# A change to a kernel

A Trainium2 kernel in raw Bass. Each change is traced through the code before it is run; then its result is given, and at the end why.

## The inputs

The reference program's inputs, by name, type and shape:

~~~text
x: float32 [8, 256, 128]
cond_1024: float32 [8, 128]
mask_BxS_ik0: int32 [8, 256]
L0_cond_norm_w: float32 [128]
L0_cond_scale_w: float32 [128, 128]
L0_cond_scale_b: float32 [128]
L0_cond_shift_w: float32 [128, 128]
L0_cond_shift_b: float32 [128]
L0_cond_qkv_w: float32 [384, 128]
L0_cond_proj_w: float32 [128, 128]
L0_cond_proj_b: float32 [128]
L0_cond_mlp_w1: float32 [1024, 128]
L0_cond_mlp_b1: float32 [1024]
L0_cond_mlp_w2: float32 [128, 512]
L0_cond_mlp_b2: float32 [128]
~~~

## The kernel

This version passes the check below. Lines that stand in the diff are not repeated here, as marked.

~~~python
from contextlib import ExitStack
import concourse.bass as bass
from concourse import mybir
F32 = mybir.dt.float32
BF16 = mybir.dt.bfloat16
I32 = mybir.dt.int32
U32 = mybir.dt.uint32
ALU = mybir.AluOpType
ACT = mybir.ActivationFunctionType
AX = mybir.AxisListType
C = 128
B, N = 8, 256
TOK = B * N
H, D = 16, 8
MLP = 4 * C
G = H // 2
CH = 512
NC = TOK // CH
BC = CH // N
KT = N // 128
VW = D + 1
EPS = 1e-6
MASKED = -float(2 ** 100)
ONES_BF16 = 0x3F803F80
RUNS = [(0, 3), (3 * D, 2), (5 * D, 1)]
ROW_MASK = 6 * D
# ... lines 27 to 32 stand in the diff
    return 2 * u + (max(u, 1) - 1) // 4
def turn_item(k):
    return min(2 * (4 * k + 5), 2 * UNITS) + k
# ... lines 36 to 42 stand in the diff
            return ctx.enter_context(nc.sbuf_tensor(name, shape, dt))
        def sem(name):
            return ctx.enter_context(nc.semaphore(name))
        x_sb = sb("x_sb", [C, TOK])
        c_sb = sb("c_sb", [C, B])
        vec = sb("vec", [C, NVEC])
        mask_sb = sb("mask_sb", [B, N], I32)
        scale_w = sb("scale_w", [C, C])
        shift_w = sb("shift_w", [C, C])
# ... lines 52 to 96 stand in the diff
        s_x = [sem(f"s_x{c}") for c in range(NC)]
        s_wa = sem("s_wa")
        s_wb = sem("s_wb")
        s_const = sem("s_const")
        s_fill = sem("s_fill")
        s_sig = sem("s_sig")
        s_cond = sem("s_cond")
        s_small = sem("s_small")
        s_tab = sem("s_tab")
        s_sq = sem("s_sq")
        s_ss = sem("s_ss")
        s_rs = sem("s_rs")
        s_inv = sem("s_inv")
# ... lines 110 to 123 stand in the diff
        s_mp = sem("s_mp")
        s_mr = [sem(f"s_mr{i}") for i in range(2)]
        s_b = sem("s_b")
        s_e = sem("s_e")
        s_pv = sem("s_pv")
        s_od = sem("s_od")
        s_ow = [sem(f"s_ow{i}") for i in range(2)]
        s_or = [sem(f"s_or{c}") for c in range(NC)]
        s_on = sem("s_on")
        s_proj = sem("s_proj")
        s_y = sem("s_y")
        s_sq2 = sem("s_sq2")
        s_ss2 = sem("s_ss2")
        s_rs2 = sem("s_rs2")
        s_xn2 = sem("s_xn2")
        s_h2 = sem("s_h2")
        s_w1 = sem("s_w1")
        s_th = sem("s_th")
        s_silu = sem("s_silu")
        s_gated = sem("s_gated")
        s_w2 = sem("s_w2")
        s_out = sem("s_out")
        s_store = sem("s_store")
        block = ctx.enter_context(nc.Block())
        def stack_row(par, r):
# ... lines 149 to 219 stand in the diff
            sp.wait_ge(s_store, 16 * NC)
        @block.gpsimd
        def _(pool):
            nc.gpsimd.memset(mean_w[:, :], 1.0 / C).then_inc(s_const, 1)
            nc.gpsimd.memset(ident[:, :], 0.0).then_inc(s_const, 1)
            nc.gpsimd.memset(eye8[:, :], 0.0).then_inc(s_const, 1)
            pool.wait_ge(s_const, 3)
            nc.gpsimd.affine_select(out=eye8[:, :], in_=eye8[:, :], compare_op=ALU.not_equal, fill=1.0, base=0,
                                    pattern=[[-1, B]], channel_multiplier=1).then_inc(s_const, 1)
            nc.gpsimd.affine_select(out=ident[:, :], in_=ident[:, :], compare_op=ALU.not_equal, fill=1.0, base=0,
                                    pattern=[[-1, C]], channel_multiplier=1).then_inc(s_const, 1)
# ... lines 231 to 267 stand in the diff
            pe.wait_ge(s_cond, 2)
            nc.tensor.matmul(bank[:, 0, 0:B], scale_w[:, :], cond[:, :], start=True, stop=True)
            nc.tensor.matmul(bank[:, 1, 0:B], shift_w[:, :], cond[:, :], start=True, stop=True).then_inc(s_small, 1)
            pe.wait_ge(s_const, 6)
            pe.wait_ge(s_tab, 5)
            nc.tensor.matmul(bank[:, 2, 0:B], ones[:, :], any_diag[:, :], start=True, stop=True).then_inc(s_small, 1)
            def mean_square(c):
                pe.wait_ge(s_sq, c + 1)
                if c >= 2:
# ... lines 277 to 290 stand in the diff
                    pe.wait_ge(s_v_out, c)
                for t in range(CH // C):
                    mm = nc.tensor.matmul(bank[:, 7, t * C:(t + 1) * C], h[:, c % 2, t * C:(t + 1) * C],
                                          qkv_w[:, 2 * C:3 * C], start=True, stop=True)
# ... lines 295 to 309 stand in the diff
                n = turn_item(k)
                pe.wait_ge(s_ad, n - 1)
# ... lines 312 to 330 stand in the diff
                b, g = divmod(2 * q, G)
                k = q // 2
                pe.wait_ge(s_e, 2 * q + 2)
                if q == 0:
                    pe.wait_ge(s_zero, 1)
                if q % 2 == 0 and k >= 2:
                    pe.wait_ge(s_od, k - 1)
                for t in range(KT):
                    for j in range(4):
                        mm = nc.tensor.matmul(bank[32 * j:32 * j + VW, 6 + k % 2, (q % 2) * N:(q % 2 + 1) * N],
                                              v_all[:, b, t, 2 * g + j, :],
# ... lines 342 to 348 stand in the diff
            pe.wait_ge(s_const, 8)
            pe.wait_ge(s_v_out, NC)
            for u in range(UNITS):
                if u + G < UNITS:
                    query_scores(u + G)
                if u % 4 == 0 and u < UNITS - 4:
                    turn_maxima(u // 4 + 1)
# ... lines 356 to 395 stand in the diff
                act.wait_ge(s_x[c], 16)
                if c >= 2:
                    act.wait_ge(s_ss, c - 1)
                nc.scalar.activation(sq[:, c % 2, :], x_sb[:, c * CH:(c + 1) * CH], ACT.Square).then_inc(s_sq, 1)
            def power(t, exponent, s, n):
                nc.scalar.activation(t, t, ACT.Ln).then_inc(s, 1)
                act.wait_ge(s, n)
# ... lines 403 to 474 stand in the diff
            dve.wait_ge(s_tab, 3)
            nc.vector.tensor_reduce(out=any_valid[:, :], in_=valid[:, :], axis=AX.X, op=ALU.max).then_inc(s_tab, 1)
            dve.wait_ge(s_tab, 4)
            nc.vector.reciprocal(sig[:, :], sig[:, :]).then_inc(s_cond, 1)
            dve.wait_ge(s_cond, 1)
            nc.vector.tensor_tensor(cond[:, :], c_sb[:, :], sig[:, :], ALU.mult).then_inc(s_cond, 1)
            dve.wait_ge(s_const, 5)
            nc.vector.tensor_scalar(any_diag[:, :], eye8[:, :], any_valid[:, :], None, ALU.mult).then_inc(s_tab, 1)
            nc.vector.tensor_scalar(valid[:, :], valid[:, :], 1.0, -MASKED, ALU.subtract, ALU.mult).then_inc(s_cond, 1)
# ... lines 484 to 490 stand in the diff
                                    ALU.add, ALU.add).then_inc(s_tab, 1)
            dve.wait_ge(s_tab, 9)
            nc.vector.tensor_scalar(gain[:, :], gain[:, :], 0.1, 10.0, ALU.max, ALU.min).then_inc(s_tab, 1)
            dve.wait_ge(s_tab, 10)
            nc.vector.tensor_scalar(gain[:, :], gain[:, :], vec[:, V_NORM:V_NORM + 1], None, ALU.mult).then_inc(s_tab, 1)
# ... lines 496 to 502 stand in the diff
                for i in range(BC):
                    b = BC * c + i
                    if c >= 2:
# ... lines 506 to 540 stand in the diff
                    dve.wait_ge(s_mp, 2 * (k - 1))
# ... lines 542 to 577 stand in the diff
            def add_out(c):
                dve.wait_ge(s_w2, c + 1)
# ... lines 580 to 595 stand in the diff
def kernel(x, cond_1024, mask_BxS_ik0, L0_cond_norm_w, L0_cond_scale_w, L0_cond_scale_b, L0_cond_shift_w,
           L0_cond_shift_b, L0_cond_qkv_w, L0_cond_proj_w, L0_cond_proj_b, L0_cond_mlp_w1, L0_cond_mlp_b1,
           L0_cond_mlp_w2, L0_cond_mlp_b2):
    import numpy as np
    import concourse.bacc as bacc
    from concourse.bass_utils import run_bass_kernel_spmd
    def turned(a):
# ... lines 603 to 609 stand in the diff
        "mask": np.ascontiguousarray(mask_BxS_ik0),
        "vecs": turned(np.concatenate(vectors, axis=0)),
        "scale_wt": turned(L0_cond_scale_w),
        "shift_wt": turned(L0_cond_shift_w),
        "qkv_wt": turned(L0_cond_qkv_w),
        "proj_wt": turned(L0_cond_proj_w),
        "w1_t": turned(L0_cond_mlp_w1),
        "w2_t": np.ascontiguousarray(w2),
    }
    nc = bacc.Bacc("TRN2", target_bir_lowering=False, num_devices=1)
    args = [nc.dram_tensor(name, a.shape, mybir.dt.from_np(a.dtype), kind="ExternalInput").ap()
            for name, a in arrays.items()]
    out_t = nc.dram_tensor("out_t", (C, TOK), F32, kind="ExternalOutput").ap()
    build(nc, *args, out_t)
    result = run_bass_kernel_spmd(nc, [arrays], core_ids=[0]).results[0]["out_t"]
    return np.ascontiguousarray(result.T).reshape(B, N, C)
~~~

## The check

Each version is built for the chip and then run in the instruction-level simulator with its race detector on. The run must end, and the outputs must be finite and agree with the reference within bounds. A version can fail by a data race, a semaphore race, a deadlock, NaN or inf, wrong values, a read of memory that it has not written, or a refusal by the build. The simulator fills memory that was never written with NaN and refuses most reads of bytes that still belong to an earlier tile.

## Change 1, to the kernel above

~~~diff
--- before.py
+++ after.py
@@ -27,6 +27,8 @@
 ROW_MAX = ROW_MASK + 1
 HALVES = 2 * B
 UNITS = B * G
+MT = MLP // C
+LATE = 4
 V_NORM, V_SCALE_B, V_SHIFT_B, V_PROJ_B, V_B2, V_B1 = 0, 1, 2, 3, 4, 5
 NVEC = V_B1 + 2 * MLP // C
 def unit_item(u):
@@ -36,7 +38,7 @@
 def build(nc, x_t, c_t, mask, vecs, scale_wt, shift_wt, qkv_wt, proj_wt, w1_t, w2_t, out_t):
     q_parts = nc.dram_tensor("q_parts", [H, 3, D, TOK], BF16).ap()
     k_parts = nc.dram_tensor("k_parts", [H, 3, D, TOK], BF16).ap()
-    o_rows = nc.dram_tensor("o_rows", [B, H, VW, N], F32).ap()
+    o_rows = nc.dram_tensor("o_rows", [B, H, 32, N], F32).ap()
     ctx = ExitStack()
     with ctx:
         def sb(name, shape, dt=F32):
@@ -52,45 +54,44 @@
         qkv_w = sb("qkv_w", [C, 3 * C])
         proj_w = sb("proj_w", [C, C])
         w1 = sb("w1", [C, 2 * MLP])
-        w2 = sb("w2", [C, MLP // C, C])
+        w2 = sb("w2", [C, MT, C])
         mean_w = sb("mean_w", [C, C])
         ones = sb("ones", [B, C])
         ident = sb("ident", [C, C], BF16)
         eye8 = sb("eye8", [B, B])
-        ones_row = sb("ones_row", [1, G * N], BF16)
+        ones_row = sb("ones_row", [1, CH], BF16)
         sig = sb("sig", [C, B])
         cond = sb("cond", [C, B])
         gain = sb("gain", [C, B])
         shift = sb("shift", [C, B])
-        half_b1 = sb("half_b1", [C, MLP // C])
+        half_b1 = sb("half_b1", [C, MT])
         valid = sb("valid", [B, N])
         any_valid = sb("any_valid", [B, 1])
         any_diag = sb("any_diag", [B, B])
         mask_add = sb("mask_add", [B, N], BF16)
-        q_scale = sb("q_scale", [C, B])
+        any_all = sb("any_all", [C, B])
         sq = sb("sq", [C, 2, CH])
-        rs = sb("rs", [C, 2, CH])
+        rs = sb("rs", [C, NC, CH])
         xn = sb("xn", [C, 2, CH])
         h = sb("h", [C, 2, CH])
-        qk = sb("qk", [C, 2, 2, CH])
+        o_den = sb("o_den", [C, NC, CH])
         rest = sb("rest", [C, 2, 2, CH])
         parts = sb("parts", [C, 2, 2, 3, CH], BF16)
         v_all = sb("v_all", [C, B, KT, H, VW])
-        k_stack = sb("k_stack", [C, B, G, N], BF16)
-        q_stack = [sb(f"q_stack{p}", [C, B, G, N], BF16) for p in range(2)]
-        neg_max = sb("neg_max", [C, 2, G, KT])
-        max_parts = sb("max_parts", [C, 2, KT, 2, G], BF16)
+        k_stack = sb("k_stack", [C, NC, G, CH], BF16)
+        q_stack = [sb(f"q_stack{p}", [C, NC, G, CH], BF16) for p in range(2)]
+        neg_max = sb("neg_max", [C, 2, KT, 2, G // 2])
+        max_parts = sb("max_parts", [C, 2, KT, 2, 2, G // 2], BF16)
         max_rows = sb("max_rows", [2 * G, 2, N], BF16)
         p_exp = sb("p_exp", [C, 4, 2, KT, N])
         o_sb = sb("o_sb", [C, 2, CH])
         o_num = sb("o_num", [C, NC, CH])
-        o_den = qk.rearrange("p c i t -> p (c i) t")
         y = rest.rearrange("p c i t -> p (c i) t")
         sq2, rs2 = sq, parts.rearrange("p c i j t -> p (c i j t)").bitcast(F32)[:, 0:NC * CH].rearrange("p (c t) -> p c t", c=NC)
-        after_attention = p_exp.rearrange("p u r t q -> p (u r t q)").rearrange("p (s t) -> p s t", t=CH)
-        h2 = after_attention[:, 0:NC, :]
-        x1_half, th, silu = qk[:, 0, :, :], qk[:, 1, :, :], xn
-        gated = after_attention[:, NC:NC + 3, :]
+        free = k_stack[:, 0:NC - 1, :, :].rearrange("p c g t -> p (c g t)").bitcast(F32)\
+                                         .rearrange("p (s t) -> p s t", t=CH)
+        xn2 = h2 = free[:, 0:NC, :]
+        x1_half, th, gated, silu = free[:, 4:6, :], free[:, 6:8, :], free[:, 8:11, :], xn
         out_sb = o_num
         bank = ctx.enter_context(nc.psum_tensor("bank", [C, 8, CH], F32))
         s_in = sem("s_in")
@@ -110,14 +111,16 @@
         s_inv2 = sem("s_inv2")
         s_rec = sem("s_rec")
         s_xn = sem("s_xn")
+        s_mid = sem("s_mid")
         s_h = sem("s_h")
         s_qk = sem("s_qk")
         s_v = sem("s_v")
-        s_qk_out = sem("s_qk_out")
+        s_part0 = [sem("s_part0_q"), sem("s_part0_k")]
+        s_rest = [sem("s_rest_q"), sem("s_rest_k")]
         s_v_out = sem("s_v_out")
         s_split = [sem("s_split_q"), sem("s_split_k")]
         s_pw = [sem(f"s_pw{i}") for i in range(2)]
-        s_stack = [sem(f"s_stack{b}") for b in range(B)]
+        s_stack = [sem(f"s_stack{c}") for c in range(NC)]
         s_zero = sem("s_zero")
         s_a = sem("s_a")
         s_ad = sem("s_ad")
@@ -149,71 +152,54 @@
             return 64 * par + r
         @block.sync
         def _(sp):
+            sp.dma_start(x_sb[:, 0:CH], x_t[:, 0:CH]).then_inc(s_x[0], 16)
             sp.dma_start(c_sb[:, :], c_t).then_inc(s_in, 16)
             sp.dma_start(vec[:, :], vecs).then_inc(s_in, 16)
             sp.dma_start(mask_sb[:, :], mask).then_inc(s_in, 16)
-            sp.dma_start(x_sb[:, 0:CH], x_t[:, 0:CH]).then_inc(s_x[0], 16)
+            sp.dma_start(x_sb[:, CH:2 * CH], x_t[:, CH:2 * CH]).then_inc(s_x[1], 16)
             sp.dma_start(scale_w[:, :], scale_wt).then_inc(s_wa, 16)
             sp.dma_start(shift_w[:, :], shift_wt).then_inc(s_wa, 16)
             sp.dma_start(qkv_w[:, :], qkv_wt).then_inc(s_wa, 16)
-            for c in range(1, NC):
+            for c in range(2, NC):
                 sp.dma_start(x_sb[:, c * CH:(c + 1) * CH], x_t[:, c * CH:(c + 1) * CH]).then_inc(s_x[c], 16)
             sp.dma_start(proj_w[:, :], proj_wt).then_inc(s_wb, 16)
             sp.dma_start(w1[:, :], w1_t).then_inc(s_wb, 16)
             sp.dma_start(w2[:, :, :], w2_t).then_inc(s_wb, 16)
             for c in range(NC):
-                for i, (scratch, s) in enumerate(((q_parts, s_split[0]), (k_parts, s_split[1]))):
-                    sp.wait_ge(s, 4 * (c + 1))
+                for i, scratch in enumerate((q_parts, k_parts)):
+                    sp.wait_ge(s_split[i], 2 * (c + 1))
                     for j in range(3):
                         sp.dma_start(scratch[:, j, :, c * CH:(c + 1) * CH],
                                      parts[:, c % 2, i, j, :]).then_inc(s_pw[c % 2], 16)
                 sp.wait_ge(s_pw[c % 2], 96 * (c // 2 + 1))
                 if c == 0:
                     sp.wait_ge(s_tab, 6)
-                for b in range(BC * c, BC * c + BC):
-                    sp.wait_ge(s_fill, 3 * (b + 1))
-                    for par in range(2):
-                        for first, n in RUNS:
-                            for stack, scratch, j in ((k_stack, k_parts, 3 - n), (q_stack[par], q_parts, 0)):
-                                rows = scratch.rearrange("(g r) j d t -> r (j d) g t", r=2)
-                                sp.dma_start(stack[stack_row(par, first):stack_row(par, first + n * D), b, :, :],
-                                             rows[par, j * D:(j + n) * D, :, b * N:(b + 1) * N]).then_inc(s_stack[b], 16)
-                        r = stack_row(par, ROW_MASK)
-                        sp.dma_start(k_stack[r:r + 1, b, :, :],
-                                     mask_add[b:b + 1, :].unsqueeze(1).to_broadcast([1, G, N])).then_inc(s_stack[b], 16)
-                        sp.dma_start(q_stack[par][r:r + 1, b, :, :],
-                                     ones_row[:, :].rearrange("a (g t) -> a g t", g=G)).then_inc(s_stack[b], 16)
-            def rows_of_maxima(k):
-                b, half = divmod(k, 2)
-                sp.wait_ge(s_ad, turn_item(k) + 1)
-                for j in range(2):
-                    for par in range(2):
-                        r = stack_row(par, ROW_MAX + j)
-                        sp.dma_start(q_stack[par][r:r + 1, b, 4 * half:4 * half + 4, :],
-                                     max_rows[8 * j + 4 * par:8 * j + 4 * par + 4, k % 2, :]).then_inc(s_mr[k % 2], 16)
-            def store_rows(k):
+                sp.wait_ge(s_fill, 3 * (c + 1))
+                for par in range(2):
+                    for first, n in RUNS:
+                        for stack, scratch, j in ((k_stack, k_parts, 3 - n), (q_stack[par], q_parts, 0)):
+                            rows = scratch.rearrange("(g r) j d t -> r (j d) g t", r=2)
+                            sp.dma_start(stack[stack_row(par, first):stack_row(par, first + n * D), c, :, :],
+                                         rows[par, j * D:(j + n) * D, :, c * CH:(c + 1) * CH]).then_inc(s_stack[c], 16)
+                    r = stack_row(par, ROW_MASK)
+                    for i in range(BC):
+                        b = BC * c + i
+                        sp.dma_start(k_stack[r:r + 1, c, :, i * N:(i + 1) * N],
+                                     mask_add[b:b + 1, :].unsqueeze(1).to_broadcast([1, G, N])).then_inc(s_stack[c], 16)
+                    sp.dma_start(q_stack[par][r:r + 1, c, :, :],
+                                 ones_row[:, :].unsqueeze(1).to_broadcast([1, G, CH])).then_inc(s_stack[c], 16)
+            for k in range(HALVES):
                 b, half = divmod(k, 2)
                 sp.wait_ge(s_od, k + 1)
-                for j in range(4):
-                    dst = o_rows[b, 8 * half:8 * half + 8, :, :].rearrange("(q j) r t -> j r q t", j=4)
-                    sp.dma_start(dst[j], o_sb[32 * j:32 * j + VW, k % 2, :].rearrange("r (q t) -> r q t", q=2))\
-                      .then_inc(s_ow[k % 2], 16)
-            def load_channels(b):
-                for i in range(2):
-                    sp.wait_ge(s_ow[i], 64 * (b + 1))
-                c, at = divmod(b, BC)
-                sp.dma_start(o_num[:, c, at * N:(at + 1) * N], o_rows[b, :, 0:D, :]).then_inc(s_or[c], 16)
-                for i in range(H):
-                    sp.dma_start(o_den[D * i:D * (i + 1), c, at * N:(at + 1) * N],
-                                 o_rows[b, i, D:D + 1, :].to_broadcast([D, N])).then_inc(s_or[c], 16)
-            rows_of_maxima(0)
-            rows_of_maxima(1)
-            for k in range(HALVES):
-                if k + 2 < HALVES:
-                    rows_of_maxima(k + 2)
-                store_rows(k)
-                if k % 2:
-                    load_channels(k // 2)
+                dst = o_rows[b, 8 * half:8 * half + 8, :, :].rearrange("(q j) r t -> (j r) q t", j=4)
+                sp.dma_start(dst, o_sb[:, k % 2, :].rearrange("r (q t) -> r q t", q=2)).then_inc(s_ow[k % 2], 16)
+                if half:
+                    for i in range(2):
+                        sp.wait_ge(s_ow[i], 16 * (b + 1))
+                    c, at = divmod(b, BC)
+                    sp.dma_start(o_num[:, c, at * N:(at + 1) * N], o_rows[b, :, 0:D, :]).then_inc(s_or[c], 16)
+                    sp.dma_start(o_den[:, c, at * N:(at + 1) * N],
+                                 o_rows[b, :, D:D + 1, :].to_broadcast([H, D, N])).then_inc(s_or[c], 16)
             for c in range(NC):
                 sp.wait_ge(s_out, c + 1)
                 sp.dma_start(out_t[:, c * CH:(c + 1) * CH], out_sb[:, c, :]).then_inc(s_store, 16)
@@ -231,37 +217,34 @@
             nc.gpsimd.memset(ones[:, :], 1.0).then_inc(s_const, 1)
             nc.gpsimd.memset(ones_row[:, :], 1.0).then_inc(s_const, 1)
             nc.gpsimd.memset(v_all[:, :, :, :, D:VW], 1.0).then_inc(s_const, 1)
-            def fill(b):
-                words = [t[:, b, :, :].rearrange("p g t -> p (g t)").bitcast(U32) for t in (k_stack, *q_stack)]
-                nc.gpsimd.memset(words[0], ONES_BF16).then_inc(s_fill, 1)
-                nc.gpsimd.memset(words[1], 0).then_inc(s_fill, 1)
-                nc.gpsimd.memset(words[2], 0).then_inc(s_fill, 1)
+            def fill(c):
+                for stack, word in ((k_stack, ONES_BF16), (q_stack[0], 0), (q_stack[1], 0)):
+                    nc.gpsimd.memset(stack[:, c, :, :].rearrange("p g t -> p (g t)").bitcast(U32), word)\
+                      .then_inc(s_fill, 1)
+            def last_part(c):
+                pool.wait_ge(s_mid, c + 1)
+                nc.gpsimd.tensor_tensor(parts[:, c % 2, 1, 0, :], rest[:, c % 2, 1, :], parts[:, c % 2, 1, 1, :],
+                                        ALU.subtract).then_inc(s_split[1], 2)
             fill(0)
             for c in range(NC):
-                for b in range(BC * c, BC * c + BC):
-                    at = (b % BC) * N
-                    pool.wait_ge(s_xn, b + 1)
-                    if c >= 2:
-                        pool.wait_ge(s_v, c - 1)
-                    nc.gpsimd.tensor_scalar(h[:, c % 2, at:at + N], xn[:, c % 2, at:at + N], shift[:, b:b + 1], None,
-                                            ALU.add).then_inc(s_h, 1)
-                for b in range(BC * c + 1, min(BC * c + 1 + BC, B)):
-                    fill(b)
+                last_part(c)
+                if c + 1 < NC:
+                    fill(c + 1)
             for k in range(HALVES):
                 pool.wait_ge(s_ad, unit_item(4 * k + 3) + 2)
                 if k >= 2:
                     pool.wait_ge(s_a, turn_item(k - 2) + 1)
-                neg = neg_max[:, k % 2, :, :].rearrange("p g q -> p q g")
-                nc.gpsimd.tensor_copy(max_parts[:, k % 2, :, 0, :], neg).then_inc(s_mp, 1)
+                neg = neg_max[:, k % 2, :, :, :]
+                nc.gpsimd.tensor_copy(max_parts[:, k % 2, :, :, 0, :], neg).then_inc(s_mp, 1)
                 pool.wait_ge(s_mp, 2 * k + 1)
-                nc.gpsimd.tensor_tensor(max_parts[:, k % 2, :, 1, :], neg, max_parts[:, k % 2, :, 0, :],
+                nc.gpsimd.tensor_tensor(max_parts[:, k % 2, :, :, 1, :], neg, max_parts[:, k % 2, :, :, 0, :],
                                         ALU.subtract).then_inc(s_mp, 1)
-            for c in range(NC):
-                for b in range(BC * c, BC * c + BC):
-                    at = (b % BC) * N
-                    pool.wait_ge(s_xn2, b + 1)
-                    nc.gpsimd.tensor_scalar(h2[:, c, at:at + N], h2[:, c, at:at + N], shift[:, b:b + 1], None,
-                                            ALU.add).then_inc(s_h2, 1)
+                pool.wait_ge(s_ad, turn_item(k) + 1)
+                c, at = divmod(k // 2, BC)
+                for par in range(2):
+                    r = stack_row(par, ROW_MAX)
+                    pool.dma_start(q_stack[par][r:r + 2, c, 4 * (k % 2):4 * (k % 2) + 4, at * N:(at + 1) * N],
+                                   max_rows[8 * par:8 * par + 8, k % 2, :]).then_inc(s_mr[k % 2], 16)
         @block.tensor
         def _(pe):
             pe.wait_ge(s_wa, 48)
@@ -277,14 +260,11 @@
                     pe.wait_ge(s_rs, c - 1)
                 nc.tensor.matmul(bank[:, 3 + c % 2, :], mean_w[:, :], sq[:, c % 2, :],
                                  start=True, stop=True).then_inc(s_ss, 1)
-            mean_square(0)
-            for c in range(NC):
-                if c + 1 < NC:
-                    mean_square(c + 1)
+            def qkv(c):
                 pe.wait_ge(s_h, BC * (c + 1))
                 for i in range(2):
                     if c >= 1:
-                        pe.wait_ge(s_qk_out, 3 * (c - 1) + (2, 3)[i])
+                        pe.wait_ge(s_rest[i], (BC, 1)[i] * c)
                     nc.tensor.matmul(bank[:, 5 + i, :], qkv_w[:, i * C:(i + 1) * C], h[:, c % 2, :],
                                      start=True, stop=True).then_inc(s_qk, 1)
                 if c >= 1:
@@ -295,15 +275,17 @@
                 mm.then_inc(s_v, 1)
             def query_scores(u):
                 b, g = divmod(u, G)
-                if g == 0:
-                    pe.wait_ge(s_stack[b], 16 * 16)
+                c, at = b // BC, (b % BC) * N
+                if u % (BC * G) == 0:
+                    pe.wait_ge(s_stack[c], 16 * 18)
                 for par in range(2):
                     n = unit_item(u) + par
                     if n >= 2:
                         pe.wait_ge(s_ad, n - 1)
                     for t in range(KT):
                         mm = nc.tensor.matmul(bank[:, n % 2, t * N:(t + 1) * N],
-                                              q_stack[par][:, b, g, t * 128:(t + 1) * 128], k_stack[:, b, g, :],
+                                              q_stack[par][:, c, g, at + t * 128:at + (t + 1) * 128],
+                                              k_stack[:, c, g, at:at + N],
                                               start=True, stop=True)
                     mm.then_inc(s_a, 1)
             def turn_maxima(k):
@@ -312,19 +294,22 @@
                 pe.wait_ge(s_mp, 2 * (k + 1))
                 for t in range(KT):
                     mm = nc.tensor.transpose(bank[0:2 * G, n % 2, t * 64:(t + 1) * 64].bitcast(BF16),
-                                             max_parts[:, k % 2, t, :, :].rearrange("p j g -> p (j g)"), ident[:, :])
+                                             max_parts[:, k % 2, t, :, :, :].rearrange("p r j g -> p (r j g)"),
+                                             ident[:, :])
                 mm.then_inc(s_a, 1)
             def key_scores(u):
                 b, g = divmod(u, G)
+                c, at = b // BC, (b % BC) * N
                 if g % 4 == 0:
                     k = u // 4
-                    pe.wait_ge(s_mr[k % 2], 64 * (k // 2 + 1))
+                    pe.wait_ge(s_mr[k % 2], 32 * (k // 2 + 1))
                 if u >= 2:
                     pe.wait_ge(s_e, u - 1)
                 for t in range(KT):
                     for par in range(2):
                         mm = nc.tensor.matmul(bank[:, 2 + 2 * (u % 2) + par, t * N:(t + 1) * N],
-                                              k_stack[:, b, g, t * 128:(t + 1) * 128], q_stack[par][:, b, g, :],
+                                              k_stack[:, c, g, at + t * 128:at + (t + 1) * 128],
+                                              q_stack[par][:, c, g, at:at + N],
                                               start=True, stop=True)
                 mm.then_inc(s_b, 1)
             def p_times_v(q):
@@ -342,7 +327,58 @@
                                               p_exp[:, (2 * q + j // 2) % 4, j % 2, t, :],
                                               start=(t == 0), stop=(t == KT - 1), tile_position=(0, 32 * j))
                 mm.then_inc(s_pv, 1)
-            for u in range(G):
+            def project(c):
+                pe.wait_ge(s_on, c + 1)
+                if c == 0:
+                    pe.wait_ge(s_wb, 48)
+                    pe.wait_ge(s_ad, turn_item(HALVES - 1) + 1)
+                if c == 2:
+                    pe.wait_ge(s_y, 1)
+                if c == 3:
+                    pe.wait_ge(s_rs2, 2)
+                nc.tensor.matmul(bank[:, c % 2 if c < 3 else 0, :], proj_w[:, :], o_num[:, c, :],
+                                 start=True, stop=True).then_inc(s_proj, 1)
+            def mean_square_2(c):
+                pe.wait_ge(s_sq2, c + 1)
+                if c < 2:
+                    pe.wait_ge(s_y, c + 2)
+                else:
+                    pe.wait_ge(s_rs2, 2 * c - 3)
+                nc.tensor.matmul(bank[:, (c + 1) % 2 if c < 3 else 1, :], mean_w[:, :], sq2[:, c % 2, :],
+                                 start=True, stop=True).then_inc(s_ss2, 1)
+            def mlp_in(n):
+                c, m = divmod(n, MT)
+                if m == 0:
+                    pe.wait_ge(s_h2, BC * (c + 1))
+                if n < 2:
+                    pe.wait_ge(s_e, UNITS)
+                else:
+                    pe.wait_ge(s_gated, n - 1)
+                for i in range(2):
+                    nc.tensor.matmul(bank[:, 2 + 2 * (n % 2) + i, :], w1[:, i * MLP + m * C:i * MLP + (m + 1) * C],
+                                     h2[:, c, :], start=True, stop=True).then_inc(s_w1, 1)
+            def mlp_out(n):
+                c, m = divmod(n, MT)
+                pe.wait_ge(s_gated, n + 1)
+                if n == 0:
+                    pe.wait_ge(s_od, HALVES)
+                if m == 0 and c >= 2:
+                    pe.wait_ge(s_out, c - 1)
+                mm = nc.tensor.matmul(bank[:, 6 + c % 2, :], w2[:, m, :], gated[:, n % 3, :],
+                                      start=(m == 0), stop=(m == MT - 1))
+                if m == MT - 1:
+                    mm.then_inc(s_w2, 1)
+            mean_square(0)
+            mean_square(1)
+            mean_square(2)
+            qkv(0)
+            mean_square(3)
+            qkv(1)
+            qkv(2)
+            for u in range(4):
+                query_scores(u)
+            qkv(3)
+            for u in range(4, G):
                 query_scores(u)
                 if u == 4:
                     turn_maxima(0)
@@ -356,40 +392,23 @@
                 key_scores(u)
                 if u % 2 == 0 and u >= 2:
                     p_times_v(u // 2 - 1)
+                if UNITS - G <= u < UNITS - G + 3:
+                    project(u - (UNITS - G))
+                if UNITS - G + 3 <= u < UNITS - G + 6:
+                    mean_square_2(u - (UNITS - G) - 3)
             p_times_v(UNITS // 2 - 1)
-            pe.wait_ge(s_wb, 48)
-            for c in range(NC):
-                pe.wait_ge(s_on, c + 1)
-                nc.tensor.matmul(bank[:, c, :], proj_w[:, :], o_num[:, c, :], start=True, stop=True).then_inc(s_proj, 1)
-            for c in range(NC):
-                pe.wait_ge(s_sq2, c + 1)
-                nc.tensor.matmul(bank[:, 4 + c, :], mean_w[:, :], sq2[:, c % 2, :],
-                                 start=True, stop=True).then_inc(s_ss2, 1)
-            def mlp_out(n):
-                c, m = divmod(n, MLP // C)
-                pe.wait_ge(s_gated, n + 1)
-                if m == 0 and c >= 2:
-                    pe.wait_ge(s_out, c - 1)
-                mm = nc.tensor.matmul(bank[:, 6 + c % 2, :], w2[:, m, :], gated[:, n % 3, :],
-                                      start=(m == 0), stop=(m == MLP // C - 1))
-                if m == MLP // C - 1:
-                    mm.then_inc(s_w2, 1)
-            pe.wait_ge(s_rs2, NC)
-            for n in range(NC * MLP // C):
-                c, m = divmod(n, MLP // C)
-                if m == 0:
-                    pe.wait_ge(s_h2, BC * (c + 1))
-                if n >= 3:
-                    pe.wait_ge(s_gated, n - 2)
-                nc.tensor.matmul(bank[:, 2 * (n % 3), :], w1[:, m * C:(m + 1) * C], h2[:, c, :],
-                                 start=True, stop=True).then_inc(s_w1, 1)
-                nc.tensor.matmul(bank[:, 2 * (n % 3) + 1, :], w1[:, MLP + m * C:MLP + (m + 1) * C], h2[:, c, :],
-                                 start=True, stop=True).then_inc(s_w1, 1)
+            for n in range(NC * MT):
+                mlp_in(n)
                 if n >= 1:
                     mlp_out(n - 1)
-            mlp_out(NC * MLP // C - 1)
+                if n == LATE:
+                    project(NC - 1)
+                if n == LATE + 2:
+                    mean_square_2(NC - 1)
+            mlp_out(NC * MT - 1)
         @block.scalar
         def _(act):
+            nc.scalar.preload_act_table_set("natural_log_exp_and_others")
             act.wait_ge(s_in, 48)
             nc.scalar.activation(sig[:, :], c_sb[:, :], ACT.Exp, scale=-1.0).then_inc(s_sig, 1)
             def square(c):
@@ -403,72 +422,112 @@
                 nc.scalar.activation(t, t, ACT.Exp, scale=exponent).then_inc(s, 1)
             def inverse_norm(c):
                 act.wait_ge(s_rs, c + 1)
-                power(rs[:, c % 2, :], -0.5, s_inv, 2 * c + 1)
-            square(0)
-            square(1)
-            inverse_norm(0)
-            inverse_norm(1)
-            act.wait_ge(s_tab, 7)
-            for c in range(NC):
+                power(rs[:, c, :], -0.5, s_inv, 2 * c + 1)
+            def shifted(c):
+                for b in range(BC * c, BC * c + BC):
+                    at = (b % BC) * N
+                    act.wait_ge(s_xn, b + 1)
+                    if c >= 2:
+                        act.wait_ge(s_v, c - 1)
+                    nc.scalar.activation(h[:, c % 2, at:at + N], xn[:, c % 2, at:at + N], ACT.Identity,
+                                         bias=shift[:, b:b + 1]).then_inc(s_h, 1)
+            def first_parts(c):
+                if c >= 2:
+                    act.wait_ge(s_pw[c % 2], 96 * (c // 2))
                 act.wait_ge(s_qk, 2 * c + 1)
-                if c >= 2:
-                    act.wait_ge(s_split[0], 4 * (c - 1))
                 for i in range(BC):
-                    nc.scalar.activation(qk[:, c % 2, 0, i * N:(i + 1) * N], bank[:, 5, i * N:(i + 1) * N], ACT.Copy,
-                                         scale=q_scale[:, BC * c + i:BC * c + i + 1]).then_inc(s_qk_out, 1)
+                    nc.scalar.activation(parts[:, c % 2, 0, 0, i * N:(i + 1) * N], bank[:, 5, i * N:(i + 1) * N],
+                                         ACT.Copy, scale=any_all[:, BC * c + i:BC * c + i + 1]).then_inc(s_part0[0], 1)
                 act.wait_ge(s_qk, 2 * c + 2)
-                if c >= 2:
-                    act.wait_ge(s_split[1], 4 * (c - 1))
-                nc.scalar.activation(qk[:, c % 2, 1, :], bank[:, 6, :], ACT.Copy).then_inc(s_qk_out, 1)
+                nc.scalar.activation(parts[:, c % 2, 1, 2, :], bank[:, 6, :], ACT.Copy).then_inc(s_part0[1], 1)
+            def values(c):
                 act.wait_ge(s_v, c + 1)
                 nc.scalar.activation(v_all[:, BC * c:BC * (c + 1), :, :, 0:D],
                                      bank[:, 7, :].rearrange("p (b t h d) -> p b t h d", b=BC, t=KT, h=H),
                                      ACT.Copy).then_inc(s_v_out, 1)
-                if c + 2 < NC:
-                    square(c + 2)
-                    inverse_norm(c + 2)
+            square(0)
+            square(1)
+            inverse_norm(0)
+            square(2)
+            act.wait_ge(s_tab, 9)
+            shifted(0)
+            inverse_norm(1)
+            square(3)
+            shifted(1)
+            first_parts(0)
+            values(0)
+            inverse_norm(2)
+            shifted(2)
+            first_parts(1)
+            values(1)
+            inverse_norm(3)
+            shifted(3)
+            for c in range(2, NC):
+                first_parts(c)
+                values(c)
             def drain_output(k):
                 act.wait_ge(s_pv, 2 * k + 2)
                 if k >= 2:
-                    act.wait_ge(s_ow[k % 2], 64 * (k // 2))
+                    act.wait_ge(s_ow[k % 2], 16 * (k // 2))
                 nc.scalar.activation(o_sb[:, k % 2, :], bank[:, 6 + k % 2, :], ACT.Copy).then_inc(s_od, 1)
             def inverse_sum(c):
-                act.wait_ge(s_or[c], 16 * BC * (H + 1))
+                act.wait_ge(s_or[c], 32 * BC)
                 power(o_den[:, c, :], -1.0, s_rec, 2 * c + 1)
+            def square_2(c):
+                act.wait_ge(s_y, c + 1)
+                if c >= 2:
+                    act.wait_ge(s_ss2, c - 1)
+                nc.scalar.activation(sq2[:, c % 2, :], y[:, c, :], ACT.Square).then_inc(s_sq2, 1)
+            def inverse_norm_2(c):
+                act.wait_ge(s_rs2, c + 1)
+                power(rs2[:, c, :], -0.5, s_inv2, 2 * c + 1)
+            def shifted_2(c):
+                for b in range(BC * c, BC * c + BC):
+                    at = (b % BC) * N
+                    act.wait_ge(s_xn2, b + 1)
+                    nc.scalar.activation(h2[:, c, at:at + N], xn2[:, c, at:at + N], ACT.Identity,
+                                         bias=shift[:, b:b + 1]).then_inc(s_h2, 1)
             for u in range(UNITS):
                 act.wait_ge(s_b, u + 1)
                 if u >= 4:
                     act.wait_ge(s_pv, u // 2 - 1)
                 nc.scalar.activation(p_exp[:, u % 4, :, :, :],
                                      bank[:, 2 + 2 * (u % 2):4 + 2 * (u % 2), :].rearrange("p r (t q) -> p r t q", t=KT),
-                                     ACT.Exp).then_inc(s_e, 1)
+                                     ACT.Exp, scale=D ** -0.5).then_inc(s_e, 1)
                 if u % 4 == 1 and u >= 5:
                     drain_output(u // 4 - 1)
-                if u % 16 == 12 and u >= 16:
+                if u % 16 == 7 and u >= 16:
                     inverse_sum(u // 16 - 1)
+                if UNITS - 5 <= u < UNITS - 2:
+                    square_2(u - (UNITS - 5))
+                if u == UNITS - 1:
+                    inverse_norm_2(0)
             drain_output(HALVES - 1)
-            inverse_sum(NC - 1)
-            for c in range(NC):
-                act.wait_ge(s_y, c + 1)
-                if c >= 2:
-                    act.wait_ge(s_ss2, c - 1)
-                nc.scalar.activation(sq2[:, c % 2, :], y[:, c, :], ACT.Square).then_inc(s_sq2, 1)
-            for c in range(NC):
-                act.wait_ge(s_rs2, c + 1)
-                power(rs2[:, c, :], -0.5, s_inv2, 2 * c + 1)
-            for n in range(NC * MLP // C):
-                m = n % (MLP // C)
+            shifted_2(0)
+            for c in range(1, NC - 1):
+                inverse_norm_2(c)
+                shifted_2(c)
+            for n in range(NC * MT):
+                m = n % MT
                 act.wait_ge(s_w1, 2 * n + 1)
                 if n >= 2:
                     act.wait_ge(s_silu, n - 1)
-                nc.scalar.activation(x1_half[:, n % 2, :], bank[:, 2 * (n % 3), :], ACT.Identity,
+                nc.scalar.activation(x1_half[:, n % 2, :], bank[:, 2 + 2 * (n % 2), :], ACT.Identity,
                                      bias=half_b1[:, m:m + 1], scale=0.5).then_inc(s_th, 1)
-                nc.scalar.activation(th[:, n % 2, :], bank[:, 2 * (n % 3), :], ACT.Tanh,
+                nc.scalar.activation(th[:, n % 2, :], bank[:, 2 + 2 * (n % 2), :], ACT.Tanh,
                                      bias=half_b1[:, m:m + 1], scale=0.5).then_inc(s_th, 1)
+                if n == LATE - 1:
+                    inverse_sum(NC - 1)
+                if n == LATE + 1:
+                    square_2(NC - 1)
+                if n == LATE + 3:
+                    inverse_norm_2(NC - 1)
+                if n == LATE + 4:
+                    shifted_2(NC - 1)
         @block.vector
         def _(dve):
             dve.wait_ge(s_in, 48)
-            nc.vector.tensor_scalar(half_b1[:, :], vec[:, V_B1:V_B1 + MLP // C], 0.5, None, ALU.mult).then_inc(s_tab, 1)
+            nc.vector.tensor_scalar(half_b1[:, :], vec[:, V_B1:V_B1 + MT], 0.5, None, ALU.mult).then_inc(s_tab, 1)
             nc.vector.tensor_scalar(valid[:, :], mask_sb[:, :], 0.0, None, ALU.not_equal).then_inc(s_tab, 1)
             dve.wait_ge(s_sig, 1)
             nc.vector.tensor_scalar(sig[:, :], sig[:, :], 1.0, None, ALU.add).then_inc(s_tab, 1)
@@ -484,7 +543,7 @@
             dve.wait_ge(s_cond, 3)
             nc.vector.tensor_scalar(mask_add[:, :], valid[:, :], any_valid[:, :], None, ALU.mult).then_inc(s_tab, 1)
             dve.wait_ge(s_small, 2)
-            nc.vector.tensor_scalar(q_scale[:, :], bank[:, 2, 0:B], D ** -0.5, None, ALU.mult).then_inc(s_tab, 1)
+            nc.vector.tensor_copy(any_all[:, :], bank[:, 2, 0:B]).then_inc(s_tab, 1)
             nc.vector.tensor_scalar(shift[:, :], bank[:, 1, 0:B], vec[:, V_SHIFT_B:V_SHIFT_B + 1], None,
                                     ALU.add).then_inc(s_tab, 1)
             nc.vector.tensor_scalar(gain[:, :], bank[:, 0, 0:B], vec[:, V_SCALE_B:V_SCALE_B + 1], 1.0,
@@ -496,7 +555,7 @@
             dve.wait_ge(s_tab, 11)
             def guard(c):
                 dve.wait_ge(s_ss, c + 1)
-                nc.vector.tensor_scalar(rs[:, c % 2, :], bank[:, 3 + c % 2, :], EPS * EPS, None,
+                nc.vector.tensor_scalar(rs[:, c, :], bank[:, 3 + c % 2, :], EPS * EPS, None,
                                         ALU.max).then_inc(s_rs, 1)
             def norm(c):
                 dve.wait_ge(s_inv, 2 * c + 2)
@@ -506,35 +565,27 @@
                         dve.wait_ge(s_h, b - 3)
                     nc.vector.scalar_tensor_tensor(out=xn[:, c % 2, i * N:(i + 1) * N],
                                                    in0=x_sb[:, b * N:(b + 1) * N], scalar=gain[:, b:b + 1],
-                                                   in1=rs[:, c % 2, i * N:(i + 1) * N],
+                                                   in1=rs[:, c, i * N:(i + 1) * N],
                                                    op0=ALU.mult, op1=ALU.mult).then_inc(s_xn, 1)
-            def split(c, i):
-                dve.wait_ge(s_qk_out, 3 * c + 2 + i)
+            def split(c):
+                q_part, k_part, rest_q, rest_k = parts[:, c % 2, 0, :, :], parts[:, c % 2, 1, :, :], *(
+                    rest[:, c % 2, i, :] for i in range(2))
                 if c >= 2:
-                    dve.wait_ge(s_pw[c % 2], 96 * (c // 2))
-                src, r = qk[:, c % 2, i, :], rest[:, c % 2, i, :]
-                part = [parts[:, c % 2, i, (2 - j if i else j), :] for j in range(3)]
-                s, done = s_split[i], 4 * c
-                nc.vector.tensor_copy(part[0], src).then_inc(s, 1)
-                dve.wait_ge(s, done + 1)
-                nc.vector.tensor_tensor(r, src, part[0], ALU.subtract).then_inc(s, 1)
-                dve.wait_ge(s, done + 2)
-                nc.vector.tensor_copy(part[1], r).then_inc(s, 1)
-                dve.wait_ge(s, done + 3)
-                nc.vector.tensor_tensor(part[2], r, part[1], ALU.subtract).then_inc(s, 1)
-            guard(0)
-            guard(1)
-            norm(0)
-            for c in range(NC):
-                if c + 1 < NC:
-                    norm(c + 1)
-                if c + 2 < NC:
-                    guard(c + 2)
-                for i in range(2):
-                    split(c, i)
-            dve.wait_ge(s_qk_out, 3 * NC)
-            dve.wait_ge(s_v_out, NC)
-            nc.vector.memset(bank[:, 6:8, :], 0.0).then_inc(s_zero, 1)
+                    dve.wait_ge(s_split[1], 2 * (c - 1))
+                dve.wait_ge(s_part0[0], BC * (c + 1))
+                for i in range(BC):
+                    at = slice(i * N, (i + 1) * N)
+                    nc.vector.scalar_tensor_tensor(out=rest_q[:, at], in0=bank[:, 5, at],
+                                                   scalar=any_all[:, BC * c + i:BC * c + i + 1], in1=q_part[:, 0, at],
+                                                   op0=ALU.mult, op1=ALU.subtract).then_inc(s_rest[0], 1)
+                dve.wait_ge(s_part0[1], c + 1)
+                nc.vector.tensor_tensor(rest_k, bank[:, 6, :], k_part[:, 2, :], ALU.subtract).then_inc(s_rest[1], 1)
+                dve.wait_ge(s_rest[0], BC * (c + 1))
+                nc.vector.tensor_copy(q_part[:, 1, :], rest_q).then_inc(s_split[0], 1)
+                dve.wait_ge(s_rest[1], c + 1)
+                nc.vector.tensor_copy(k_part[:, 1, :], rest_k).then_inc(s_mid, 1)
+                dve.wait_ge(s_split[0], 2 * c + 1)
+                nc.vector.tensor_tensor(q_part[:, 2, :], rest_q, q_part[:, 1, :], ALU.subtract).then_inc(s_split[0], 1)
             def maxima(u):
                 k, g = divmod(u, 4)
                 if g == 0 and k >= 2:
@@ -542,36 +593,33 @@
                 for par in range(2):
                     n = unit_item(u) + par
                     dve.wait_ge(s_a, n + 1)
-                    nc.vector.tensor_reduce(out=neg_max[:, k % 2, 4 * par + g, :],
+                    nc.vector.tensor_reduce(out=neg_max[:, k % 2, :, par, g],
                                             in_=bank[:, n % 2, :].rearrange("p (t k) -> p t k", t=KT),
                                             axis=AX.X, op=ALU.max, negate=True).then_inc(s_ad, 1)
             def turned(k):
                 n = turn_item(k)
                 dve.wait_ge(s_a, n + 1)
                 if k >= 2:
-                    dve.wait_ge(s_mr[k % 2], 64 * (k // 2))
+                    dve.wait_ge(s_mr[k % 2], 32 * (k // 2))
                 nc.vector.tensor_copy(max_rows[:, k % 2, :],
                                       bank[0:2 * G, n % 2, 0:2 * 64].bitcast(BF16)).then_inc(s_ad, 1)
-            for u in range(UNITS):
-                maxima(u)
-                if u % 4 == 0 and u >= 4:
-                    turned(u // 4 - 1)
-            turned(HALVES - 1)
-            for c in range(NC):
+            def over_sum(c):
                 dve.wait_ge(s_rec, 2 * c + 2)
                 nc.vector.tensor_tensor(o_num[:, c, :], o_num[:, c, :], o_den[:, c, :], ALU.mult).then_inc(s_on, 1)
-            for c in range(NC):
+            def residual(c):
                 dve.wait_ge(s_proj, c + 1)
-                nc.vector.scalar_tensor_tensor(out=y[:, c, :], in0=bank[:, c, :], scalar=vec[:, V_PROJ_B:V_PROJ_B + 1],
+                nc.vector.scalar_tensor_tensor(out=y[:, c, :], in0=bank[:, c % 2 if c < 3 else 0, :],
+                                               scalar=vec[:, V_PROJ_B:V_PROJ_B + 1],
                                                in1=x_sb[:, c * CH:(c + 1) * CH], op0=ALU.add, op1=ALU.add).then_inc(s_y, 1)
-            for c in range(NC):
+            def guard_2(c):
                 dve.wait_ge(s_ss2, c + 1)
-                nc.vector.tensor_scalar(rs2[:, c, :], bank[:, 4 + c, :], EPS * EPS, None, ALU.max).then_inc(s_rs2, 1)
-            for c in range(NC):
+                nc.vector.tensor_scalar(rs2[:, c, :], bank[:, (c + 1) % 2 if c < 3 else 1, :], EPS * EPS, None,
+                                        ALU.max).then_inc(s_rs2, 1)
+            def norm_2(c):
                 dve.wait_ge(s_inv2, 2 * c + 2)
                 for i in range(BC):
                     b = BC * c + i
-                    nc.vector.scalar_tensor_tensor(out=h2[:, c, i * N:(i + 1) * N],
+                    nc.vector.scalar_tensor_tensor(out=xn2[:, c, i * N:(i + 1) * N],
                                                    in0=y[:, c, i * N:(i + 1) * N], scalar=gain[:, b:b + 1],
                                                    in1=rs2[:, c, i * N:(i + 1) * N],
                                                    op0=ALU.mult, op1=ALU.mult).then_inc(s_xn2, 1)
@@ -580,16 +628,54 @@
                 nc.vector.scalar_tensor_tensor(out=out_sb[:, c, :], in0=bank[:, 6 + c % 2, :],
                                                scalar=vec[:, V_B2:V_B2 + 1], in1=y[:, c, :],
                                                op0=ALU.add, op1=ALU.add).then_inc(s_out, 1)
-            for n in range(NC * MLP // C):
-                c, m = divmod(n, MLP // C)
+            guard(0)
+            guard(1)
+            norm(0)
+            guard(2)
+            norm(1)
+            split(0)
+            guard(3)
+            norm(2)
+            split(1)
+            norm(3)
+            split(2)
+            for u in range(4):
+                maxima(u)
+            split(3)
+            dve.wait_ge(s_v_out, NC)
+            nc.vector.memset(bank[:, 6:8, :], 0.0).then_inc(s_zero, 1)
+            for u in range(4, UNITS):
+                maxima(u)
+                if u % 4 == 0:
+                    turned(u // 4 - 1)
+                if u % 16 == 1 and u >= 33:
+                    over_sum(u // 16 - 2)
+            turned(HALVES - 1)
+            over_sum(2)
+            for c in range(3):
+                residual(c)
+            for c in range(3):
+                guard_2(c)
+            for c in range(3):
+                norm_2(c)
+            for n in range(NC * MT):
+                c, m = divmod(n, MT)
                 dve.wait_ge(s_th, 2 * n + 2)
                 nc.vector.scalar_tensor_tensor(out=silu[:, n % 2, :], in0=th[:, n % 2, :], scalar=1.0,
                                                in1=x1_half[:, n % 2, :], op0=ALU.add, op1=ALU.mult).then_inc(s_silu, 1)
                 dve.wait_ge(s_silu, n + 1)
                 dve.wait_ge(s_w1, 2 * n + 2)
-                b1 = vec[:, V_B1 + MLP // C + m:V_B1 + MLP // C + m + 1]
-                nc.vector.scalar_tensor_tensor(out=gated[:, n % 3, :], in0=bank[:, 2 * (n % 3) + 1, :], scalar=b1,
+                b1 = vec[:, V_B1 + MT + m:V_B1 + MT + m + 1]
+                nc.vector.scalar_tensor_tensor(out=gated[:, n % 3, :], in0=bank[:, 3 + 2 * (n % 2), :], scalar=b1,
                                                in1=silu[:, n % 2, :], op0=ALU.add, op1=ALU.mult).then_inc(s_gated, 1)
+                if n == LATE - 1:
+                    over_sum(NC - 1)
+                if n == LATE:
+                    residual(NC - 1)
+                if n == LATE + 2:
+                    guard_2(NC - 1)
+                if n == LATE + 3:
+                    norm_2(NC - 1)
                 if m == 0 and c >= 1:
                     add_out(c - 1)
             add_out(NC - 1)
@@ -603,7 +689,7 @@
         return np.ascontiguousarray(np.asarray(a).T)
     vectors = [np.asarray(v).reshape(-1, C) for v in
                (L0_cond_norm_w, L0_cond_scale_b, L0_cond_shift_b, L0_cond_proj_b, L0_cond_mlp_b2, L0_cond_mlp_b1)]
-    w2 = np.asarray(L0_cond_mlp_w2).T.reshape(MLP // C, C, C).transpose(1, 0, 2)
+    w2 = np.asarray(L0_cond_mlp_w2).T.reshape(MT, C, C).transpose(1, 0, 2)
     arrays = {
         "x_t": turned(np.asarray(x).reshape(TOK, C)),
         "c_t": turned(cond_1024),
~~~

### Trace

1. Diff in order, no judgement.
- Constants `MT = 4`, `LATE = 4`; `o_rows` padded from 9 to 32 rows.
- Buffers: `ones_row` [1,512]; `any_all` replaces `q_scale`; `rs` gets 4 chunks; `o_den` is its own buffer; `qk` is gone; stacks become [C,NC,G,CH]; `neg_max`/`max_parts` relaid; `xn2`, `h2`, `x1_half`, `th`, `gated` alias `k_stack` chunks 0 to 2.
- Semaphores: `s_mid`, `s_part0`, `s_rest` new; `s_stack` per chunk.
- SP: loads reordered, stack loads per chunk, one store per half, two loads back per batch.
- Pool: fills, `last_part`, maxima, and the DMA of the maxima rows; `h` and `h2` move to ACT.
- PE: staged `qkv`; `project` and `mean_square_2` inside attention; MLP banks 2 to 5.
- ACT: table preload, `shifted`, `first_parts`, exp scale; late chunk 3.
- DVE: `split` from PSUM, zeroing moved, late chunk 3.

2. Space, in bytes per partition. Through `w2` 18516; through `mask_add` 22568; `any_all` 22600; `sq` 26696; `rs` 34888; `xn`, `h` 43080; `o_den` 51272; `rest` 59464; `parts` 71752; `v_all` 80968; three stacks of 32768 give 179272; the maxima buffers 180552; `p_exp` 196936; `o_sb` 201032; `o_num` 209224. The Trainium skill's SBUF page gives about 208 KiB usable, 212992. It fits by about 3,600, and few sizes need rounding.

3. DMA counts. Per parity: 3 runs times 2, plus 2 mask rows, plus 1 ones row, is 9; two parities 18, matching `16 * 18`. `s_mr`: two DMAs per k, `32 * (k // 2 + 1)`. `s_or[c]`: two per batch, `32 * BC` = 64. `s_ow`: one per k; SP waits on both at 16(b+1) before the next pair. `turned(k)` waits `32 * (k // 2)`, so k+2 is not in flight beside k.

4. Layout of the maxima. The transpose input is "(r j g)", so row 8·par + 4·j + g. The DMA sends rows 8·par..8·par+7 to two partitions by four groups, the same order. For o_rows, j strides 32N and r strides N, so (j r) merges into 128 rows; head 8·half + 4q + j matches the columns. Padding rows come from the zeroed bank, so nothing unwritten is copied.

5. Does the front order deadlock? DVE `split(0)` needs `first_parts(0)`; ACT reaches that after `shifted(1)`, which needs `norm(1)`, issued before `split(0)`. `guard(3)` needs `mean_square(3)`, on PE after `qkv(0)`. `norm(2)` needs `inverse_norm(2)`, on ACT after `values(0)`. `shifted(3)` needs `norm(3)`, after `split(1)`, which needs `first_parts(1)`, earlier on ACT. `qkv(3)` follows `query_scores(0..3)`; these need `s_ad` up to 6, which DVE `maxima(0..3)` supplies before `split(3)`. No cycle.

6. Banks 5 and 6. DVE reads bank 5 only after `s_part0[0]` reaches 2(c+1), so ACT is finished there. PE rewrites bank 5 after `s_rest[0]` ≥ 2c and bank 6 after `s_rest[1]` ≥ c. Can `key_scores(1)` hit bank 5 while `split(3)` reads? `split(3)` waits for its own `s_rest` counts, and `maxima(4)`, later on DVE, feeds the `s_ad` counts that PE needs for `query_scores(5)`. Ordered. The zeroing waits `s_v_out` 4, after ACT's bank reads on a strict-FIFO engine; `p_times_v(0)` waits `s_zero`.

7. `parts` and `rest` reuse. ACT waits `s_pw` 96 for c = 2, 3, and DVE's writes follow `s_part0`. `rest_k` is read by Pool; `split(2)` waits `s_split[1]` ≥ 2 and `split(3)` ≥ 4, one Pool subtraction each, since it adds 2. The Trainium skill's rule speaks of compute semaphores stepping by 1; whether a step of 2 is refused is not shown.

8. `s_tab`: half_b1 1, valid 2, sig 3, any_valid 4, any_diag 5, mask_add 6, any_all 7, shift 8, gain 9. ACT waits 9, so `shift` and `any_all` are written. Pool's `s_ad` waits: k=0 gives 8, k=1 gives 17, which is 16 maxima plus turned(0).

9. Pool now blocks in k until `turned(k)`. `maxima(4(k+1))` needs `s_mp` ≥ 2k, already given by Pool k−1; `turn_maxima(k)` needs of Pool nothing later than its own k copy and subtraction. The row DMA lands in columns of units 4k..4k+3, whose query matmuls finished before their maxima. Closed.

10. Values. Softmax scale moves from q to the exp; the maximum is subtracted before scaling, so exp(D^-0.5·(s−m)) is the same function. The k part order stays reversed: ACT index 2, DVE index 1, Pool index 0.

11. Tail aliases. A `k_stack` chunk is 8192 bytes, four f32 slots: `h2` is chunk 0, `x1_half` and `th` chunk 1, `gated` chunk 2. `norm_2` follows `s_inv2`, hence `project(0)`, which PE issues after `key_scores(56)`, in chunk 3; matmuls complete in order. `rs2` over `parts` and `y` over `rest` follow the same chain.

12. Attention tail. `project(0)` waits `s_ad` ≥ turn_item(15)+1 = 144 = 128 + 16; `turn_maxima(15)` is issued at u = 56 before it. `over_sum(2)` needs `inverse_sum(2)` at ACT u = 55, with chunk 2 drained at u = 49. `square_2(0)` at ACT u = 59 needs residual(0); `mean_square_2(0)` on PE at u = 59 follows `key_scores(59)`. Banks: project 0,1,0; mean squares 1,0,1, guarded by `s_y` 2, 3 and `s_rs2` 1.

13. Late chunk. ACT n=3 inverse_sum(3), DVE n=3 over_sum(3), PE n=4 project(3) on bank 0 after `s_rs2` 2, DVE n=4 residual(3), ACT n=5 square, PE n=6 mean on bank 1 after `s_rs2` 3, DVE n=6 guard, ACT n=7 norm power, DVE n=7 norm_2, ACT n=8 shifted_2. PE needs `s_h2` 8 only at n=12. `gated[n%3]`: mlp_in(n) follows mlp_out(n−2) on PE, so slot n−3 is free. Bank 6 is reused after `s_od` 16.

14. Weighing: every order followed closes. The riskiest new access is `norm_2` writing `xn2` over `k_stack` chunk 0, closed by `dve.wait_ge(s_inv2, 2 * c + 2)` behind `project(0)`. What remains is the builder's acceptance of the preload call and of the step of 2. The forecast is a pass.

Verdict before the run: it passes the check (chance of passing: 77 in 100).

### Result

The version passed the check.

## Why change 1 passed

A near version failed with a data race:

~~~text
PsumBankConflict: PSUM bank conflict (core 0): DVE READ(bank) and the earlier Activation READ(bank) both use PSUM bank 5, partitions 0-31, and nothing orders them: the earlier instruction is Activation instruction #15 and engine DVE is only synchronized with Activation instructions through #14.
Prior Instruction I-1701 : ACT Activation out=[dt.bfloat16@parts_set+256:[[6144, 128], [1, 256]]] in=[dt.float32@bank_set+2816:[[4096, 128], [1, 256]], 0, dt.float32@any_all_set+1:[[8, 128], [1, 1]], 0] func=ActivationFunctionType.Copy  update:S[s_part0_q]++1
[cut]
~~~

From that version to this one:

~~~diff
--- before.py
+++ after.py
@@ -332,4 +332,5 @@
                 if c == 0:
                     pe.wait_ge(s_wb, 48)
+                    pe.wait_ge(s_ad, turn_item(HALVES - 1) + 1)
                 if c == 2:
                     pe.wait_ge(s_y, 1)
@@ -496,5 +497,5 @@
                 if u % 4 == 1 and u >= 5:
                     drain_output(u // 4 - 1)
-                if u % 16 == 12 and u >= 16:
+                if u % 16 == 7 and u >= 16:
                     inverse_sum(u // 16 - 1)
                 if UNITS - 5 <= u < UNITS - 2:
@@ -572,7 +573,7 @@
                 if c >= 2:
                     dve.wait_ge(s_split[1], 2 * (c - 1))
+                dve.wait_ge(s_part0[0], BC * (c + 1))
                 for i in range(BC):
                     at = slice(i * N, (i + 1) * N)
-                    dve.wait_ge(s_part0[0], BC * c + i + 1)
                     nc.vector.scalar_tensor_tensor(out=rest_q[:, at], in0=bank[:, 5, at],
                                                    scalar=any_all[:, BC * c + i:BC * c + i + 1], in1=q_part[:, 0, at],
@@ -648,7 +649,8 @@
                 if u % 4 == 0:
                     turned(u // 4 - 1)
-                if u % 16 == 15 and u >= 31:
-                    over_sum(u // 16 - 1)
+                if u % 16 == 1 and u >= 33:
+                    over_sum(u // 16 - 2)
             turned(HALVES - 1)
+            over_sum(2)
             for c in range(3):
                 residual(c)
~~~

The easiest place to break is `split(c)`. DVE now reads matmul results straight from `bank[:, 5, at]`, where ACT's `first_parts(c)` reads the same bank in two halves and adds 1 to `s_part0[0]` after each. The line `dve.wait_ge(s_part0[0], BC * (c + 1))` stands before the loop. For c = 0 it waits for 2, so both ACT reads are complete before DVE touches bank 5.

The near version waited inside the loop for `BC * c + i + 1`. At c = 0, i = 0 that is 1. DVE then read columns 0 to 255 while ACT could still read columns 256 to 511. The message fits: ACT's input starts at element 2816 = 5·512 + 256, its scale is `any_all_set+1`, and DVE is synchronized only through #14, one instruction short of #15. The DVE access is printed only as `READ(bank)`; the i = 0 read is the likely partner.

The data dependence was satisfied, and the columns are disjoint. The deciding rule, given by the message and by the Trainium skill's PSUM page alike, is that two engines may not use one bank on the same partitions unordered, reads included. That page measured such ScalarE and VectorE reads colliding on trn2; neither version's chip run is shown (not run).

The trace in hindsight. The forecast was right. Step 6 decided it: "DVE reads bank 5 only after `s_part0[0]` reaches 2(c+1), so ACT is finished there." The near version's message shows exactly that failure with the smaller count. Step 14 named `norm_2` over `k_stack` as the riskiest access instead, though the bank 5 reads were the place that broke.

The space total of 209224 bytes and the semaphore counts in steps 3, 8, 12 and 13 recount the same.

The pass settles two doubts for the build and simulator: Pool's increment of 2 on `s_split[1]` in step 7 and the table preload in step 14 are accepted. Both had been left to the builder.

To carry over. When a change makes a second engine read a PSUM bank that another engine drains in pieces, check that its wait covers every piece in that bank on those partitions, not only the columns it needs.
